# Scratch output of the duplicate-destination search in the edge phase of a raw Bass two-layer GNN kernel

A Trainium2 kernel in raw Bass, reviewed for correctness before it was run.

## The reference

~~~python
import numpy as np
import jax
import jax.numpy as jnp
def _softmax(x, axis=-1):
    return jax.nn.softmax(x, axis=axis)
def _gelu(x):
    return jax.nn.gelu(x, approximate=True)
def _silu(x):
    return jax.nn.silu(x)
def _sigmoid(x):
    return jax.nn.sigmoid(x)
def _layernorm(x, axis=-1, eps=1e-05):
    m = jnp.mean(x, axis=axis, keepdims=True)
    v = jnp.var(x, axis=axis, keepdims=True)
    return (x - m) / jnp.sqrt(v + eps)
def _scatter_add(tgt, idx, src, axis=0):
    return tgt.at[idx].add(src)
def _segment_sum(src, seg, n):
    return jax.ops.segment_sum(src, seg, n)
kernel_name = 'mk_gnn_preln_d2_gnn_r64_f84491'
def setup_inputs(seed: int=0):
    np.random.seed(seed)
    _w = jnp.asarray
    def _rec_inputs():
        import jax
        import jax.numpy as jnp
        _gk = jax.random.key(seed)
        x = -0.0001006 + 1 * jax.random.normal(jax.random.fold_in(_gk, 1), (100000, 96), jnp.float32)
        src = jax.random.randint(jax.random.fold_in(_gk, 2), (50000,), 0, 100000, jnp.int32)
        dst = jnp.minimum((100000 * jax.random.uniform(jax.random.fold_in(_gk, 3), (50000,)) ** 2.0).astype(jnp.int32), 99999)
        _o = jnp.argsort(dst, stable=True)
        src = src[_o]
        dst = dst[_o]
        edge_attr_96 = 5.93493e-05 + 1.00006 * jax.random.normal(jax.random.fold_in(_gk, 11), (50000, 96), jnp.float32)
        return (x, src, dst, edge_attr_96)
    x, src, dst, edge_attr_96 = _rec_inputs()
    def _L0_gnn_setup():
        import jax, jax.numpy as jnp
        import numpy as np
        N_NODES = 50000
        N_EDGES = 12500
        D = 96
        LN_EPS = 1e-05
        def _layer(h, src, dst, norm, n_nodes, W, b, g, be):
            h = h @ W
            msg = h[src] * norm[:, None]
            h = jax.ops.segment_sum(msg, dst, num_segments=n_nodes) + b
            h = jnp.tanh(h)
            mu = jnp.mean(h, axis=-1, keepdims=True)
            var = jnp.mean(jnp.square(h - mu), axis=-1, keepdims=True)
            h = (h - mu) * jax.lax.rsqrt(var + LN_EPS)
            return h * g + be
        key = jax.random.key(seed)
        ks = jax.random.split(key, 4)
        x = jax.random.normal(ks[0], (N_NODES, D), dtype=jnp.float32)
        edge_index = jax.random.randint(ks[1], (2, N_EDGES), 0, N_NODES, dtype=jnp.int64)
        scale = 1.0 / np.sqrt(D)
        W0 = jax.random.normal(ks[2], (D, D), dtype=jnp.float32) * scale
        W1 = jax.random.normal(ks[3], (D, D), dtype=jnp.float32) * scale
        b0 = jnp.zeros((D,), jnp.float32)
        b1 = jnp.zeros((D,), jnp.float32)
        g0 = jnp.ones((D,), jnp.float32)
        g1 = jnp.ones((D,), jnp.float32)
        be0 = jnp.zeros((D,), jnp.float32)
        be1 = jnp.zeros((D,), jnp.float32)
        return {'x': x, 'edge_index': edge_index, 'W0': W0, 'b0': b0, 'g0': g0, 'be0': be0, 'W1': W1, 'b1': b1, 'g1': g1, 'be1': be1}
    _L0_gnn_all = _L0_gnn_setup()
    _L0_gnn_in = {k: v for k, v in _L0_gnn_all.items() if k in ('W0', 'b0', 'g0', 'be0', 'W1', 'b1', 'g1', 'be1')}
    del _L0_gnn_all
    def _L1_gnn_setup():
        import jax, jax.numpy as jnp
        import numpy as np
        N_NODES = 50000
        N_EDGES = 12500
        DIM = 96
        key = jax.random.key(seed)
        k = jax.random.split(key, 6)
        x = jax.random.normal(k[0], (N_NODES, DIM), dtype=jnp.float32)
        edge_index = jax.random.randint(k[1], (2, N_EDGES), 0, N_NODES, dtype=jnp.int64)
        edge_attr = jax.random.normal(k[2], (N_EDGES, DIM), dtype=jnp.float32)
        scale = 1.0 / np.sqrt(DIM)
        W1 = jax.random.normal(k[3], (DIM, DIM), dtype=jnp.float32) * scale
        b1 = jnp.zeros((DIM,), dtype=jnp.float32)
        W2 = jax.random.normal(k[4], (DIM, DIM), dtype=jnp.float32) * scale
        b2 = jnp.zeros((DIM,), dtype=jnp.float32)
        return {'x': x, 'edge_index': edge_index, 'edge_attr': edge_attr, 'W1': W1, 'b1': b1, 'W2': W2, 'b2': b2}
    _L1_gnn_all = _L1_gnn_setup()
    _L1_gnn_in = {k: v for k, v in _L1_gnn_all.items() if k in ('W1', 'b1', 'W2', 'b2')}
    del _L1_gnn_all
    return {'x': x, 'src': src, 'dst': dst, 'edge_attr_96': edge_attr_96, 'L0_gnn_W0': _L0_gnn_in['W0'], 'L0_gnn_b0': _L0_gnn_in['b0'], 'L0_gnn_g0': _L0_gnn_in['g0'], 'L0_gnn_be0': _L0_gnn_in['be0'], 'L0_gnn_W1': _L0_gnn_in['W1'], 'L0_gnn_b1': _L0_gnn_in['b1'], 'L0_gnn_g1': _L0_gnn_in['g1'], 'L0_gnn_be1': _L0_gnn_in['be1'], 'L1_gnn_W1': _L1_gnn_in['W1'], 'L1_gnn_b1': _L1_gnn_in['b1'], 'L1_gnn_W2': _L1_gnn_in['W2'], 'L1_gnn_b2': _L1_gnn_in['b2']}
def reference(x, src, dst, edge_attr_96, L0_gnn_W0, L0_gnn_b0, L0_gnn_g0, L0_gnn_be0, L0_gnn_W1, L0_gnn_b1, L0_gnn_g1, L0_gnn_be1, L1_gnn_W1, L1_gnn_b1, L1_gnn_W2, L1_gnn_b2):
    import jax
    import jax.numpy as jnp
    def _L0_gnn_ref(x, edge_index, W0, b0, g0, be0, W1, b1, g1, be1):
        import jax, jax.numpy as jnp
        import numpy as np
        N_NODES = 50000
        N_EDGES = 12500
        D = 96
        LN_EPS = 1e-05
        def _layer(h, src, dst, norm, n_nodes, W, b, g, be):
            h = h @ W
            msg = h[src] * norm[:, None]
            h = jax.ops.segment_sum(msg, dst, num_segments=n_nodes) + b
            h = jnp.tanh(h)
            mu = jnp.mean(h, axis=-1, keepdims=True)
            var = jnp.mean(jnp.square(h - mu), axis=-1, keepdims=True)
            h = (h - mu) * jax.lax.rsqrt(var + LN_EPS)
            return h * g + be
        n = x.shape[0]
        loops = jnp.arange(n, dtype=edge_index.dtype)
        src = jnp.concatenate([edge_index[0], loops])
        dst = jnp.concatenate([edge_index[1], loops])
        deg = jax.ops.segment_sum(jnp.ones(src.shape, x.dtype), dst, num_segments=n)
        dis = jax.lax.rsqrt(deg)
        norm = dis[src] * dis[dst]
        h = _layer(x, src, dst, norm, n, W0, b0, g0, be0)
        h = _layer(h, src, dst, norm, n, W1, b1, g1, be1)
        return h
    def _L1_gnn_ref(x, edge_index, edge_attr, W1, b1, W2, b2):
        import jax, jax.numpy as jnp
        import numpy as np
        N_NODES = 50000
        N_EDGES = 12500
        DIM = 96
        src = edge_index[0]
        dst = edge_index[1]
        msg = jax.nn.relu(x[src] + edge_attr)
        aggr = jax.ops.segment_sum(msg, dst, num_segments=x.shape[0])
        h = x + aggr
        h = jax.nn.relu(h @ W1 + b1) @ W2 + b2
        return x + jax.nn.relu(h)
    edge_index = jnp.stack([src, dst])
    h = jnp.maximum(_layernorm(x, axis=-1), 0.0)
    x = x + _L0_gnn_ref(h, edge_index, L0_gnn_W0, L0_gnn_b0, L0_gnn_g0, L0_gnn_be0, L0_gnn_W1, L0_gnn_b1, L0_gnn_g1, L0_gnn_be1)
    h = jnp.maximum(_layernorm(x, axis=-1), 0.0)
    x = x + _L1_gnn_ref(h, edge_index, edge_attr_96, L1_gnn_W1, L1_gnn_b1, L1_gnn_W2, L1_gnn_b2)
    return x
_drawn_inputs = setup_inputs
def setup_inputs(seed=0):
    import zlib
    import numpy as np
    out = dict(_drawn_inputs(seed))
    spreads = {'L0_gnn_b0': (0.0, 0.1),
     'L0_gnn_g0': (1.0, 0.2),
     'L0_gnn_be0': (0.0, 0.1),
     'L0_gnn_b1': (0.0, 0.1),
     'L0_gnn_g1': (1.0, 0.2),
     'L0_gnn_be1': (0.0, 0.1),
     'L1_gnn_b1': (0.0, 0.388),
     'L1_gnn_b2': (0.0, 0.1)}
    factors = {}
    for name, (base, spread) in spreads.items():
        noise = np.random.default_rng([zlib.crc32(name.encode()), seed]).standard_normal(out[name].shape)
        drawn = base * np.exp(spread * noise) if base else spread * noise
        out[name] = jnp.asarray(drawn.astype(out[name].dtype))
    for name, factor in factors.items():
        out[name] = (out[name] * factor).astype(out[name].dtype)
    return out
~~~

## The kernel before

This version failed with a data race:

~~~text
RaceCondition: Single-core race (core 0)
WRITE(junk) without proper synchronization with prior op WRITE(junk) which is DVE instruction #2291, but this WRITE is only synchronized with DVE instructions through #2285.
Prior Instruction I-1609 : DVE TensorScalarPtr out=[dt.float32@junk_set:[[500, 125], [1, 500]], dt.float32@earlier0_set:[[4, 125], [1, 1]]] in=[dt.float32@dst_row0_set:[[500, 125], [1, 500]], dt.float32@dst_f_set:R[DVE_tmp_1586][[400, 125], [1, 1]], dt.float32@before_set:[[2000, 125], [1, 500]]] op0=AluOpType.is_equal reverse0=False op1=AluOpType.mult reverse1=False apply_transpose=False is_tensor_scalar_addr=False is_scalar_tensor_tensor=True is_tensor_tensor_scan=False negate_second_output=False 
Current Instruction I-1610 : DVE TensorScalarPtr out=[dt.float32@junk_set:[[500, 125], [1, 500]], dt.float32@earlier0_set+1:[[4, 125], [1, 1]]] in=[dt.float32@dst_row0_set:[[500, 125], [1, 500]], dt.float32@dst_f_set:R[DVE_tmp_1593][[400, 125], [1, 1]], dt.float32@before_set+500:[[2000, 125], [1, 500]]] op0=AluOpType.is_equal reverse0=False op1=AluOpType.mult reverse1=False apply_transpose=False is_tensor_scalar_addr=False is_scalar_tensor_tensor=True is_tensor_tensor_scan=False negate_second_output=False 
~~~

~~~python
from contextlib import ExitStack
import concourse.bass as bass
from concourse import mybir
def gnn_kernel(nc, x, src, dst, edge_attr, w0, b0, g0, be0, w1, b1, g1, be1, mw1, mb1, mw2, mb2, out):
    fp32, fp16, bf16, i32 = mybir.dt.float32, mybir.dt.float16, mybir.dt.bfloat16, mybir.dt.int32
    ALU = mybir.AluOpType
    ACT = mybir.ActivationFunctionType
    ds = bass.ds
    N, D = x.shape
    E = src.shape[0]
    P, S = 128, 8
    BLOCK = P * S
    BLOCKS = -(-N // BLOCK)
    PADDED = BLOCKS * BLOCK
    TAIL_P = (N - (BLOCKS - 1) * BLOCK) // S
    EP, U = 125, 4
    PER_P = E // EP
    GROUP = EP * U
    GROUPS = PER_P // U
    SPARE = PADDED
    COLS = BLOCKS * S
    HALF = COLS // 2
    EPS = 1e-5
    assert EP * PER_P == E and GROUPS * U == PER_P and TAIL_P * S == N - (BLOCKS - 1) * BLOCK
    assert BLOCKS % 2 == 0 and GROUPS % 2 == 0 and HALF <= 512
    table = nc.dram_tensor("table", (PADDED, D), fp32, kind="Internal").ap()
    accum = nc.dram_tensor("accum", (PADDED + GROUP, D), fp32, kind="Internal").ap()
    skip = nc.dram_tensor("skip", (PADDED, D), fp32, kind="Internal").ap()
    dst_rows = nc.dram_tensor("dst_rows", (GROUPS, GROUP), fp32, kind="Internal").ap()
    def rows(t, blk, parts=P):
        return t[ds(blk * BLOCK, parts * S), :].rearrange("(p s) d -> p (s d)", s=S)
    def steps(eng, count, unroll, base, stages, peel=0):
        lags = [lag for lag, _ in stages]
        lo, hi = min(lags), max(lags)
        first = max(-(-hi // unroll), peel)
        last = (count - 1 + lo) // unroll
        def run(turn, at, k0):
            for j in range(unroll):
                for lag, stage in stages:
                    slot, q = (j - lag) % unroll, (j - lag) // unroll
                    if k0 is None:
                        n = at + q if q else at
                        stage(n, slot, n * unroll + (slot - base * unroll))
                    elif 0 <= k0 + j - lag < count:
                        stage(turn + base + q, slot, k0 + j - lag)
        for turn in range(lo // unroll, first):
            run(turn, None, turn * unroll)
        with eng.Fori(base + first, base + last) as at:
            run(None, at, None)
        for turn in range(last, -(-(count + hi) // unroll)):
            run(turn, None, turn * unroll)
    ctx = ExitStack()
    with ctx:
        def sb(name, shape, dt=fp32):
            return ctx.enter_context(nc.sbuf_tensor(name, shape, dt))
        def sbs(name, n, shape, dt=fp32):
            return [sb(f"{name}{i}", shape, dt) for i in range(n)]
        def sem(name):
            return ctx.enter_context(nc.semaphore(name))
        def sems(name, n=2):
            return [sem(f"{name}{i}") for i in range(n)]
        ident = sb("ident", [P, P])
        neg_half = sb("neg_half", [P, 1])
        w0a, w1a, mw2a = (sb(n, [D + 1, D]) for n in ("w0a", "w1a", "mw2a"))
        mw1s = sb("mw1s", [D, D])
        mb1s = sb("mb1s", [D, 1])
        gains = [sb("gain0", [P, D]), sb("gain1", [P, D])]
        shifts = [sb("shift0", [P, D]), sb("shift1", [P, D])]
        dis = sb("dis", [P, COLS])
        deg = sb("deg", [P, COLS])
        src_i = sb("src_i", [EP, PER_P], i32)
        dst_i = sb("dst_i", [EP, PER_P], i32)
        dst_f = sb("dst_f", [EP, PER_P])
        dst_sp = sb("dst_sp", [EP, PER_P])
        row_i = sb("row_i", [EP, PER_P], i32)
        part_i = sb("part_i", [EP, PER_P], i32)
        high_i = sb("high_i", [EP, PER_P], i32)
        low_i = sb("low_i", [EP, PER_P], i32)
        part_f = sb("part_f", [EP, PER_P])
        col_f = sb("col_f", [EP, PER_P])
        count_up = sb("count_up", [EP, COLS], fp16)
        hot = sbs("hot", 2, [EP, U, P + COLS], bf16)
        spare_f = sb("spare_f", [EP, U])
        place = sb("place", [EP, GROUP])
        before = sb("before", [EP, U, GROUP])
        zeros = sb("zeros", [EP, U * D])
        src_slot = sbs("src_slot", 2, [EP, U], i32)
        row_slot = sbs("row_slot", 2, [EP, U], i32)
        dst_row = sbs("dst_row", 2, [P, GROUP])
        same = sbs("same", 2, [EP, U, GROUP])
        junk = sb("junk", [EP, GROUP])
        earlier = sbs("earlier", 2, [EP, U])
        chosen = sbs("chosen", 2, [EP, U])
        got = sbs("got", 2, [EP, U, D])
        attr = sbs("attr", 2, [EP, U, D])
        message = sbs("message", 2, [EP, U, D])
        summed = sbs("summed", 2, [EP, U, D])
        x_in = sbs("x_in", 4, [P, S, D])
        a_in = sbs("a_in", 2, [P, S, D])
        scaled = sbs("scaled", 2, [P, S, D])
        turned = sbs("turned", 2, [D + 1, BLOCK])
        hidden = sbs("hidden", 2, [D + 1, BLOCK])
        tanhs = sbs("tanhs", 2, [P, S, D])
        normed = sbs("normed", 2, [P, S, D])
        gained = sbs("gained", 2, [P, S, D])
        shifted = sbs("shifted", 2, [P, S, D])
        x1 = sbs("x1", 2, [P, S, D])
        h_out = sbs("h_out", 4, [P, S, D])
        x_plus_h = sbs("x_plus_h", 2, [P, S, D])
        stats = sbs("stats", 4, [P, S, 6])
        mean2, mdiff, m2sum, mdiff2, var, rstd, ln_a, ln_b = (
            sbs(n, 4, [P, S]) for n in ("mean2", "mdiff", "m2sum", "mdiff2", "var", "rstd", "ln_a", "ln_b"))
        dis_slot = sbs("dis_slot", 2, [P, S])
        stats2 = sbs("stats2_", 2, [P, S, 6])
        mean2b, mdiffb, m2sumb, mdiff2b, varb, rstdb, ln_a2, ln_b2 = (
            sbs(n, 2, [P, S]) for n in ("mean2b", "mdiffb", "m2sumb", "mdiff2b", "varb", "rstdb", "ln_a2", "ln_b2"))
        ps = [ctx.enter_context(nc.psum_tensor(f"ps{i}", [P, 2, 512], fp32)) for i in range(4)]
        HS = S // 2 * D
        edges_in = sem("edges_in")
        weights_in = sem("weights_in")
        spare_zeroed = sem("spare_zeroed")
        consts_ready = sem("consts_ready")
        fill = sem("fill")
        ones_ready = sem("ones_ready")
        index_ready = sem("index_ready")
        index_step = sem("index_step")
        dst_rows_out = sem("dst_rows_out")
        hot_ready = sems("hot_ready")
        hot_used = sems("hot_used")
        deg_counted = sem("deg_counted")
        deg_ready = sem("deg_ready")
        dis_ready = sem("dis_ready")
        p0_x = sems("p0_x", 4)
        p0_step = sems("p0_step", 4)
        p0_var = sems("p0_var", 4)
        p0_rstd = sems("p0_rstd", 4)
        p0_ab = sems("p0_ab", 4)
        p0_applied = sems("p0_applied", 4)
        p0_stored = sems("p0_stored", 4)
        c_in, c_scaled, c_turned, c_evicted, c_mm, c_tanh = (
            sems(n) for n in ("c_in", "c_scaled", "c_turned", "c_evicted", "c_mm", "c_tanh"))
        c_step, c_var, c_rstd, c_ab, c_applied, c_gained, c_out, c_stored = (
            sems(n) for n in ("c_step", "c_var", "c_rstd", "c_ab", "c_applied", "c_gained", "c_out", "c_stored"))
        d_x, d_shifted, d_x1, d_step, d_var, d_rstd, d_ab, d_skip, d_skip_stored = (
            sems(n) for n in ("d_x", "d_shifted", "d_x1", "d_step", "d_var", "d_rstd", "d_ab", "d_skip", "d_skip_stored"))
        m_in, m_skip, m_turned, m_evicted, m_mm1, m_hidden, m_mm2, m_out, m_stored = (
            sems(n) for n in ("m_in", "m_skip", "m_turned", "m_evicted", "m_mm1", "m_hidden", "m_mm2", "m_out", "m_stored"))
        e_begun = sem("e_begun")
        e_row, e_same, e_rows, e_step, e_src, e_got, e_mm, e_summed, e_added, e_attr, e_msg = (
            sems(n) for n in ("e_row", "e_same", "e_rows", "e_step", "e_src", "e_got", "e_mm", "e_summed",
                              "e_added", "e_attr", "e_msg"))
        BT = BLOCKS // 2
        GT = GROUPS // 2
        P0_USES = [len(range(j, BLOCKS, 4)) for j in range(4)]
        def scatters_done(eng, r):
            for j in range(2):
                eng.wait_ge(e_added[j], 16 * U * GT * (r + 1))
        block = ctx.enter_context(nc.Block())
        @block.sync
        def _(sp):
            sp.dma_start(dst_i[:, :], dst.rearrange("(p c) -> p c", p=EP)).then_inc(edges_in, 16)
            sp.dma_start(src_i[:, :], src.rearrange("(p c) -> p c", p=EP)).then_inc(edges_in, 16)
            for tile, w, b in ((w0a, w0, b0), (w1a, w1, b1), (mw2a, mw2, mb2)):
                sp.dma_start(tile[0:D, :], w).then_inc(weights_in, 16)
                sp.dma_start(tile[D:D + 1, :], b.rearrange("(a d) -> a d", a=1)).then_inc(weights_in, 16)
            sp.dma_start(mw1s[:, :], mw1).then_inc(weights_in, 16)
            sp.dma_start(mb1s[:, :], mb1.rearrange("(d a) -> d a", a=1)).then_inc(weights_in, 16)
            for tile, v in ((gains[0], g0), (gains[1], g1), (shifts[0], be0), (shifts[1], be1)):
                sp.dma_start(tile[:, :], v.rearrange("(a d) -> a d", a=1).to_broadcast([P, D])).then_inc(weights_in, 16)
            sp.wait_ge(consts_ready, 1)
            sp.dma_start(accum[SPARE:SPARE + GROUP, :].rearrange("(p u) d -> p (u d)", u=U),
                         zeros[:, :]).then_inc(spare_zeroed, 16)
            sp.wait_ge(index_step, 1)
            sp.dma_start(dst_rows.rearrange("g (p u) -> p g u", u=U),
                         dst_f[:, :].rearrange("p (g u) -> p g u", u=U)).then_inc(dst_rows_out, 16)
            def load_x0(n, j, blk):
                sp.wait_ge(p0_applied[j], n)
                parts = TAIL_P if isinstance(blk, int) and blk == BLOCKS - 1 else P
                sp.dma_start(x_in[j][0:parts, :, :].rearrange("p s d -> p (s d)"),
                             rows(x, blk, parts)).then_inc(p0_x[j], 16)
            steps(sp, BLOCKS, 4, 0, [(0, load_x0)])
            sp.wait_ge(dst_rows_out, 16)
            for r in range(3):
                def load_row(n, j, g):
                    sp.wait_ge(e_same[j], n)
                    if r == 0:
                        sp.wait_ge(e_rows[j], n)
                    sp.dma_start(dst_row[j][:, :], dst_rows[ds(g, 1), :].to_broadcast([P, GROUP])
                                 ).then_inc(e_row[j], 16)
                def load_attr(n, j, g):
                    sp.wait_ge(e_msg[j], n - 2 * GT)
                    sp.dma_start(attr[j][:, :, :].rearrange("p u d -> p (u d)"),
                                 edge_attr.rearrange("(p c) d -> p (c d)", p=EP)[:, ds(g * (U * D), U * D)]
                                 ).then_inc(e_attr[j], 16)
                steps(sp, GROUPS, 2, r * GT, [(0, load_row)] + ([(0, load_attr)] if r == 2 else []))
                scatters_done(sp, r)
                if r < 2:
                    def load_accum(n, j, blk):
                        sp.wait_ge(c_scaled[j], n)
                        sp.dma_start(a_in[j][:, :, :].rearrange("p s d -> p (s d)"),
                                     rows(accum, blk)).then_inc(c_in[j], 16)
                    def load_x(n, j, blk):
                        sp.wait_ge(d_shifted[j], n - BT)
                        parts = TAIL_P if isinstance(blk, int) and blk == BLOCKS - 1 else P
                        sp.dma_start(x_in[j][0:parts, :, :].rearrange("p s d -> p (s d)"),
                                     rows(x, blk, parts)).then_inc(d_x[j], 16)
                    steps(sp, BLOCKS, 2, r * BT, [(0, load_accum)] + ([(0, load_x)] if r == 1 else []))
                else:
                    for j in range(2):
                        sp.wait_ge(d_skip_stored[j], 16 * BT)
                    def load_last(n, j, blk):
                        sp.wait_ge(m_turned[j], n)
                        sp.dma_start(a_in[j][:, :, :].rearrange("p s d -> p (s d)"),
                                     rows(accum, blk)).then_inc(m_in[j], 16)
                        sp.wait_ge(m_out[j], n)
                        sp.dma_start(x_in[j][:, :, :].rearrange("p s d -> p (s d)"),
                                     rows(skip, blk)).then_inc(m_skip[j], 16)
                    steps(sp, BLOCKS, 2, 0, [(0, load_last)])
        @block.gpsimd
        def _(pool):
            pool.memset(zeros[:, :], 0.0)
            pool.memset(neg_half[:, :], -0.5)
            pool.memset(ident[:, :], 0.0).then_inc(fill, 1)
            pool.iota(count_up[:, :], [[1, COLS]], base=0, channel_multiplier=0, allow_small_or_imprecise_dtypes=True)
            pool.iota(place[:, :], [[1, GROUP]], base=0, channel_multiplier=-U, allow_small_or_imprecise_dtypes=True)
            pool.iota(spare_f[:, :], [[EP, U]], base=SPARE, channel_multiplier=1, allow_small_or_imprecise_dtypes=True)
            pool.wait_ge(fill, 1)
            pool.affine_select(out=ident[:, :], in_=ident[:, :], compare_op=ALU.not_equal, fill=1.0,
                               base=0, pattern=[[-1, P]], channel_multiplier=1).then_inc(consts_ready, 1)
            pool.wait_ge(deg_ready, 1)
            pool.tensor_tensor(dis[:, :], deg[:, :], neg_half[:, :].to_broadcast([P, COLS]), ALU.pow
                               ).then_inc(dis_ready, 1)
            def power(var_ready, var_t, rstd_t, rstd_ready):
                def stage(n, j, blk):
                    pool.wait_ge(var_ready[j], n + 1)
                    pool.tensor_tensor(rstd_t[j][:, :], var_t[j][:, :], neg_half[:, :].to_broadcast([P, S]),
                                       ALU.pow).then_inc(rstd_ready[j], 1)
                return stage
            steps(pool, BLOCKS, 4, 0, [(0, power(p0_var, var, rstd, p0_rstd))])
            for r in range(3):
                if r == 0:
                    pool.wait_ge(spare_zeroed, 16)
                    for j in range(4):
                        pool.wait_ge(p0_stored[j], 32 * P0_USES[j])
                else:
                    for j in range(2):
                        pool.wait_ge(c_stored[j], 32 * BT * r)
                def scatter(n, j, g):
                    pool.wait_ge(e_summed[j], n + 1)
                    pool.wait_ge(e_rows[j], n + 1)
                    pool.wait_ge(e_added[1 - j], 16 * U * (n + j))
                    pool.sem_inc(e_begun, 1)
                    for u in range(U):
                        pool.indirect_dma_start(
                            out=accum[:, :], out_offset=bass.IndirectOffsetOnAxis(ap=row_slot[j][:, u:u + 1], axis=0),
                            in_=summed[j][:, u, :], in_offset=None, compute_op=ALU.add).then_inc(e_added[j], 16)
                def gather(n, j, g):
                    pool.wait_ge(e_src[j], n + 1)
                    pool.sem_inc(e_begun, 1)
                    for u in range(U):
                        pool.indirect_dma_start(
                            out=got[j][:, u, :], out_offset=None, in_=table[:, :],
                            in_offset=bass.IndirectOffsetOnAxis(ap=src_slot[j][:, u:u + 1], axis=0)
                        ).then_inc(e_got[j], 16)
                steps(pool, GROUPS, 2, r * GT, [(0, scatter), (-2, gather)])
                if r == 2:
                    continue
                last_pass = r == 1
                def gain(n, j, blk):
                    pool.wait_ge(c_applied[j], n + 1)
                    pool.wait_ge(c_out[j], n)
                    pool.tensor_tensor(gained[j][:, :, :], normed[j][:, :, :],
                                       gains[r][:, :].unsqueeze(1).to_broadcast([P, S, D]), ALU.mult
                                       ).then_inc(c_gained[j], 1)
                def shift_x(n, j, blk):
                    pool.wait_ge(d_x[j], 16 * (n + 1 - BT))
                    pool.wait_ge(c_out[j], n)
                    pool.tensor_tensor(shifted[j][:, :, :], x_in[j][:, :, :],
                                       shifts[1][:, :].unsqueeze(1).to_broadcast([P, S, D]), ALU.add
                                       ).then_inc(d_shifted[j], 1)
                def add_skip(n, j, blk):
                    pool.wait_ge(d_x1[j], n + 1 - BT)
                    pool.wait_ge(d_skip_stored[j], 16 * (n - BT))
                    pool.tensor_tensor(x_plus_h[j][:, :, :], x1[j][:, :, :], h_out[j][:, :, :], ALU.add
                                       ).then_inc(d_skip[j], 1)
                def power_d(n, j, blk):
                    pool.wait_ge(d_var[j], n + 1 - BT)
                    pool.tensor_tensor(rstdb[j][:, :], varb[j][:, :], neg_half[:, :].to_broadcast([P, S]),
                                       ALU.pow).then_inc(d_rstd[j], 1)
                if last_pass:
                    stages = [(4, add_skip), (0, power(c_var, var, rstd, c_rstd)), (1, gain), (1, shift_x), (2, power_d)]
                else:
                    stages = [(0, power(c_var, var, rstd, c_rstd)), (1, gain)]
                steps(pool, BLOCKS, 2, r * BT, stages)
        @block.vector
        def _(dve):
            for j in range(2):
                dve.memset(turned[j][D:D + 1, :], 1.0)
                dve.memset(hidden[j][D:D + 1, :], 1.0).then_inc(ones_ready, 1)
            dve.wait_ge(edges_in, 32)
            dve.tensor_copy(dst_f[:, :], dst_i[:, :]).then_inc(index_step, 1)
            dve.tensor_scalar(part_i[:, :], dst_i[:, :], 3, P - 1, ALU.arith_shift_right, ALU.bitwise_and)
            dve.tensor_scalar(high_i[:, :], dst_i[:, :], 10, 3, ALU.arith_shift_right, ALU.logical_shift_left)
            dve.tensor_scalar(low_i[:, :], dst_i[:, :], S - 1, None, ALU.bitwise_and).then_inc(index_step, 1)
            dve.wait_ge(index_step, 2)
            dve.tensor_copy(part_f[:, :], part_i[:, :])
            dve.tensor_tensor(col_f[:, :], high_i[:, :], low_i[:, :], ALU.add).then_inc(index_step, 1)
            dve.wait_ge(consts_ready, 1)
            dve.tensor_tensor(dst_sp[:, :].rearrange("p (g u) -> p g u", u=U),
                              dst_f[:, :].rearrange("p (g u) -> p g u", u=U),
                              spare_f[:, :].unsqueeze(1).to_broadcast([EP, GROUPS, U]), ALU.subtract)
            for u in range(U):
                dve.tensor_scalar(before[:, u, :], place[:, :], float(u), None, ALU.is_lt).then_inc(index_ready, 1)
            dve.wait_ge(index_step, 3)
            def one_hot(n, j, g):
                dve.wait_ge(hot_used[j], n)
                for u in range(U):
                    dve.tensor_scalar(hot[j][:, u, 0:P], count_up[:, 0:P], part_f[:, ds(g * U + u, 1)], None,
                                      ALU.is_equal)
                    last = dve.tensor_scalar(hot[j][:, u, P:P + COLS], count_up[:, :], col_f[:, ds(g * U + u, 1)],
                                             None, ALU.is_equal)
                last.then_inc(hot_ready[j], 1)
            steps(dve, GROUPS, 2, 0, [(0, one_hot)])
            dve.wait_ge(deg_counted, 1)
            dve.tensor_scalar(deg[:, :].rearrange("p (h c) -> p h c", h=2), ps[0][:, :, 0:HALF], 1.0, None,
                              ALU.add).then_inc(deg_ready, 1)
            def variance(st, m2, md, ms, md2, va, step, waits, src_t, var_ready):
                def stage(n, j, blk, k=0):
                    s = step[j]
                    for i in range(S):
                        last = dve.bn_stats(st[j][:, i, :], src_t[j][:, i, :])
                    last.then_inc(s, 1)
                    dve.wait_ge(s, 3 * (n - k) + 1)
                    dve.tensor_tensor(m2[j][:, :], st[j][:, :, 1], st[j][:, :, 4], ALU.add)
                    dve.scalar_tensor_tensor(out=ms[j][:, :], in0=st[j][:, :, 2], scalar=EPS * D,
                                             in1=st[j][:, :, 5], op0=ALU.add, op1=ALU.add)
                    dve.tensor_tensor(md[j][:, :], st[j][:, :, 1], st[j][:, :, 4], ALU.subtract).then_inc(s, 1)
                    dve.wait_ge(s, 3 * (n - k) + 2)
                    dve.scalar_tensor_tensor(out=md2[j][:, :], in0=md[j][:, :], scalar=0.25, in1=md[j][:, :],
                                             op0=ALU.mult, op1=ALU.mult).then_inc(s, 1)
                    dve.wait_ge(s, 3 * (n - k) + 3)
                    dve.scalar_tensor_tensor(out=va[j][:, :], in0=ms[j][:, :], scalar=1.0 / D, in1=md2[j][:, :],
                                             op0=ALU.mult, op1=ALU.add).then_inc(var_ready[j], 1)
                return stage
            var0 = variance(stats, mean2, mdiff, m2sum, mdiff2, var, p0_step, None, x_in, p0_var)
            def stats0(n, j, blk):
                dve.wait_ge(p0_x[j], 16 * (n + 1))
                var0(n, j, blk)
            def scales0(n, j, blk):
                dve.wait_ge(p0_rstd[j], n + 1)
                dve.wait_ge(p0_applied[j], n)
                dve.tensor_tensor(ln_a[j][:, :], rstd[j][:, :], dis[:, ds(blk * S, S)], ALU.mult
                                  ).then_inc(p0_ab[j], 1)
                dve.wait_ge(p0_ab[j], 2 * n + 1)
                dve.scalar_tensor_tensor(out=ln_b[j][:, :], in0=mean2[j][:, :], scalar=-0.5, in1=ln_a[j][:, :],
                                         op0=ALU.mult, op1=ALU.mult).then_inc(p0_ab[j], 1)
            dve.wait_ge(dis_ready, 1)
            steps(dve, BLOCKS, 4, 0, [(0, stats0), (1, scales0)])
            dve.wait_ge(index_ready, U)
            for r in range(3):
                def compare(n, j, g):
                    dve.wait_ge(e_row[j], 16 * (n + 1))
                    dve.wait_ge(e_mm[j], n)
                    for u in range(U):
                        last = dve.tensor_scalar(same[j][:, u, :], dst_row[j][0:EP, :], dst_f[:, ds(g * U + u, 1)],
                                                 None, ALU.is_equal)
                    last.then_inc(e_same[j], 1)
                def choose(n, j, g):
                    for u in range(U):
                        last = dve.scalar_tensor_tensor(
                            out=junk[:, :], in0=dst_row[j][0:EP, :], scalar=dst_f[:, ds(g * U + u, 1)],
                            in1=before[:, u, :], op0=ALU.is_equal, op1=ALU.mult, accum_out=earlier[j][:, u:u + 1])
                    last.then_inc(e_step[j], 1)
                    dve.wait_ge(e_step[j], 3 * n + 1)
                    dve.scalar_tensor_tensor(out=chosen[j][:, :], in0=earlier[j][:, :], scalar=0.0,
                                             in1=dst_sp[:, ds(g * U, U)], op0=ALU.is_equal, op1=ALU.mult
                                             ).then_inc(e_step[j], 1)
                    dve.wait_ge(e_step[j], 3 * n + 2)
                    dve.tensor_tensor(row_i[:, ds(g * U, U)], chosen[j][:, :], spare_f[:, :], ALU.add
                                      ).then_inc(e_step[j], 1)
                    dve.wait_ge(e_step[j], 3 * n + 3)
                def take_rows(n, j, g):
                    dve.wait_ge(e_added[j], 16 * U * n)
                    dve.tensor_scalar(row_slot[j][:, :], row_i[:, ds(g * U, U)], 0.0, None, ALU.add).then_inc(e_rows[j], 1)
                def add_attr(n, j, g):
                    dve.wait_ge(e_got[j], 16 * U * (n + 1))
                    dve.wait_ge(e_attr[j], 16 * (n + 1 - 2 * GT))
                    dve.tensor_tensor(message[j][:, :, :], got[j][:, :, :], attr[j][:, :, :], ALU.add
                                      ).then_inc(e_step[j], 1)
                    dve.wait_ge(e_step[j], n + 1 + GT)
                    dve.tensor_scalar(message[j][:, :, :], message[j][:, :, :], 0.0, None, ALU.max
                                      ).then_inc(e_msg[j], 1)
                stages = [(0, compare)]
                if r == 0:
                    stages.append((0, choose))
                stages.append((0, take_rows))
                if r == 2:
                    stages.append((0, add_attr))
                steps(dve, GROUPS, 2, r * GT, stages)
                if r == 2:
                    continue
                last_pass = r == 1
                def scale(n, j, blk):
                    dve.wait_ge(c_in[j], 16 * (n + 1))
                    dve.wait_ge(c_turned[j], n)
                    dve.tensor_tensor(scaled[j][:, :, :], a_in[j][:, :, :],
                                      dis[:, ds(blk * S, S)].unsqueeze(2).to_broadcast([P, S, D]), ALU.mult
                                      ).then_inc(c_scaled[j], 1)
                var1 = variance(stats, mean2, mdiff, m2sum, mdiff2, var, c_step, None, tanhs, c_var)
                def stats1(n, j, blk):
                    dve.wait_ge(c_tanh[j], n + 1)
                    var1(n, j, blk)
                def scales1(n, j, blk):
                    dve.wait_ge(c_rstd[j], n + 1)
                    dve.wait_ge(c_applied[j], n)
                    if last_pass:
                        dve.tensor_copy(ln_a[j][:, :], rstd[j][:, :]).then_inc(c_ab[j], 1)
                    else:
                        dve.tensor_scalar(dis_slot[j][:, :], dis[:, ds(blk * S, S)], 1.0, None, ALU.mult)
                        dve.tensor_tensor(ln_a[j][:, :], rstd[j][:, :], dis[:, ds(blk * S, S)], ALU.mult
                                          ).then_inc(c_ab[j], 1)
                    dve.wait_ge(c_ab[j], 2 * n + 1)
                    dve.scalar_tensor_tensor(out=ln_b[j][:, :], in0=mean2[j][:, :], scalar=-0.5, in1=ln_a[j][:, :],
                                             op0=ALU.mult, op1=ALU.mult).then_inc(c_ab[j], 1)
                def add_shift(n, j, blk):
                    dve.wait_ge(c_gained[j], n + 1)
                    dve.wait_ge(c_stored[j], 32 * n)
                    for i in range(S):
                        last = dve.scalar_tensor_tensor(out=h_out[j][:, i, :], in0=shifts[0][:, :],
                                                        scalar=dis_slot[j][:, i:i + 1], in1=gained[j][:, i, :],
                                                        op0=ALU.mult, op1=ALU.add)
                    last.then_inc(c_out[j], 1)
                var2 = variance(stats2, mean2b, mdiffb, m2sumb, mdiff2b, varb, d_step, None, x1, d_var)
                def residual(n, j, blk):
                    dve.wait_ge(c_gained[j], n + 1)
                    dve.wait_ge(d_shifted[j], n + 1 - BT)
                    dve.wait_ge(d_skip[j], n - BT)
                    dve.tensor_tensor(x1[j][:, :, :], gained[j][:, :, :], shifted[j][:, :, :], ALU.add
                                      ).then_inc(c_out[j], 1)
                    dve.wait_ge(c_out[j], n + 1)
                    var2(n, j, blk, k=BT)
                def scales2(n, j, blk):
                    dve.wait_ge(d_rstd[j], n + 1 - BT)
                    dve.wait_ge(d_x1[j], n - BT)
                    dve.tensor_copy(ln_a2[j][:, :], rstdb[j][:, :])
                    dve.scalar_tensor_tensor(out=ln_b2[j][:, :], in0=mean2b[j][:, :], scalar=-0.5,
                                             in1=rstdb[j][:, :], op0=ALU.mult, op1=ALU.mult).then_inc(d_ab[j], 1)
                if last_pass:
                    stages = [(-2, scale), (1, scales1), (0, stats1), (3, scales2), (2, residual)]
                else:
                    stages = [(-2, scale), (1, scales1), (0, stats1), (2, add_shift)]
                steps(dve, BLOCKS, 2, r * BT, stages)
            def finish(n, j, blk):
                dve.wait_ge(m_mm2[j], n + 1)
                dve.wait_ge(m_skip[j], 16 * (n + 1))
                dve.wait_ge(m_stored[j], 16 * n)
                dve.scalar_tensor_tensor(out=h_out[j][:, :, :].rearrange("p (h s) d -> p h (s d)", h=2),
                                         in0=ps[2 + j][:, :, 0:HS], scalar=0.0,
                                         in1=x_in[j][:, :, :].rearrange("p (h s) d -> p h (s d)", h=2),
                                         op0=ALU.max, op1=ALU.add).then_inc(m_out[j], 1)
            steps(dve, BLOCKS, 2, 0, [(0, finish)])
        @block.scalar
        def _(act):
            def apply0(n, j, blk):
                act.wait_ge(p0_ab[j], 2 * n + 2)
                act.wait_ge(p0_stored[j], 32 * n)
                for i in range(S):
                    last = act.activation(h_out[j][:, i, :], x_in[j][:, i, :], ACT.Relu,
                                          bias=ln_b[j][:, i:i + 1], scale=ln_a[j][:, i:i + 1])
                last.then_inc(p0_applied[j], 1)
            def store0(n, j, blk):
                act.wait_ge(p0_applied[j], n + 1)
                for t in (table, accum):
                    act.dma_start(rows(t, blk), h_out[j][:, :, :].rearrange("p s d -> p (s d)")
                                  ).then_inc(p0_stored[j], 16)
            steps(act, BLOCKS, 4, 0, [(2, store0), (1, apply0)])
            for r in range(3):
                def take_src(n, j, g):
                    act.wait_ge(e_mm[j], n)
                    act.copy(src_slot[j][:, :], src_i[:, ds(g * U, U)]).then_inc(e_src[j], 1)
                def evict_sums(n, j, g):
                    act.wait_ge(e_mm[j], n + 1)
                    act.wait_ge(e_added[j], 16 * U * n)
                    act.copy(summed[j][:, :, :].rearrange("p u d -> p (u d)"), ps[j][0:EP, 0, 0:U * D]
                             ).then_inc(e_summed[j], 1)
                steps(act, GROUPS, 2, r * GT, [(-2, take_src), (0, evict_sums)])
                if r == 2:
                    continue
                last_pass = r == 1
                def evict(n, j, blk):
                    act.wait_ge(c_turned[j], n + 1)
                    act.wait_ge(c_mm[j], n)
                    act.copy(turned[j][0:D, :].rearrange("p (h c) -> p h c", h=2), ps[j][0:D, :, :]
                             ).then_inc(c_evicted[j], 1)
                def tanh(n, j, blk):
                    act.wait_ge(c_mm[j], n + 1)
                    act.wait_ge(c_applied[j], n)
                    act.activation(tanhs[j][:, :, :].rearrange("p (h s) d -> p h (s d)", h=2),
                                   ps[2 + j][:, :, 0:HS], ACT.Tanh).then_inc(c_tanh[j], 1)
                def apply(n, j, blk):
                    act.wait_ge(c_ab[j], 2 * n + 2)
                    act.wait_ge(c_gained[j], n)
                    for i in range(S):
                        last = act.activation(normed[j][:, i, :], tanhs[j][:, i, :], ACT.Identity,
                                              bias=ln_b[j][:, i:i + 1], scale=ln_a[j][:, i:i + 1])
                    last.then_inc(c_applied[j], 1)
                def apply2(n, j, blk):
                    act.wait_ge(d_ab[j], n + 1 - BT)
                    act.wait_ge(c_stored[j], 32 * n)
                    act.wait_ge(d_skip[j], n - BT)
                    for i in range(S):
                        last = act.activation(h_out[j][:, i, :], x1[j][:, i, :], ACT.Relu,
                                              bias=ln_b2[j][:, i:i + 1], scale=ln_a2[j][:, i:i + 1])
                    last.then_inc(d_x1[j], 1)
                def store(n, j, blk):
                    if last_pass:
                        act.wait_ge(d_x1[j], n + 1 - BT)
                    else:
                        act.wait_ge(c_out[j], n + 1)
                    for t in (table, accum):
                        act.dma_start(rows(t, blk), h_out[j][:, :, :].rearrange("p s d -> p (s d)")
                                      ).then_inc(c_stored[j], 16)
                def store_skip(n, j, blk):
                    act.wait_ge(d_skip[j], n + 1 - BT)
                    act.dma_start(rows(skip, blk), x_plus_h[j][:, :, :].rearrange("p s d -> p (s d)")
                                  ).then_inc(d_skip_stored[j], 16)
                if last_pass:
                    stages = [(4, store), (5, store_skip), (-1, evict), (0, tanh), (1, apply), (3, apply2)]
                else:
                    stages = [(3, store), (-1, evict), (0, tanh), (1, apply)]
                steps(act, BLOCKS, 2, r * BT, stages)
            def evict_last(n, j, blk):
                act.wait_ge(m_turned[j], n + 1)
                act.wait_ge(m_mm1[j], n)
                act.copy(turned[j][0:D, :].rearrange("p (h c) -> p h c", h=2), ps[0][0:D, :, :]
                         ).then_inc(m_evicted[j], 1)
            def hide(n, j, blk):
                act.wait_ge(m_mm1[j], n + 1)
                act.wait_ge(m_mm2[j], n)
                act.activation(hidden[j][0:D, :].rearrange("p (h c) -> p h c", h=2), ps[1][0:D, :, :],
                               ACT.Relu, bias=mb1s[:, :]).then_inc(m_hidden[j], 1)
            def store_out(n, j, blk):
                act.wait_ge(m_out[j], n + 1)
                parts = TAIL_P if isinstance(blk, int) and blk == BLOCKS - 1 else P
                act.dma_start(rows(out, blk, parts), h_out[j][0:parts, :, :].rearrange("p s d -> p (s d)")
                              ).then_inc(m_stored[j], 16)
            steps(act, BLOCKS, 2, 0, [(2, store_out), (0, hide), (-1, evict_last)])
            for j in range(2):
                act.wait_ge(m_stored[j], 16 * BT)
        @block.tensor
        def _(pe):
            def count(n, j, g):
                pe.wait_ge(hot_ready[j], n + 1)
                for u in range(U):
                    for h in range(2):
                        last = pe.matmul(ps[0][:, h, 0:HALF], hot[j][:, u, 0:P],
                                         hot[j][:, u, P + h * HALF:P + (h + 1) * HALF],
                                         start=isinstance(g, int) and g == 0 and u == 0,
                                         stop=isinstance(g, int) and g == GROUPS - 1 and u == U - 1)
                last.then_inc(hot_used[j], 1)
                if isinstance(g, int) and g == GROUPS - 1:
                    pe.wait_ge(hot_used[j], n + 1)
                    pe.sem_inc(deg_counted, 1)
            steps(pe, GROUPS, 2, 0, [(0, count)], peel=1)
            pe.wait_ge(weights_in, 16 * 12)
            pe.wait_ge(ones_ready, 2)
            pe.wait_ge(consts_ready, 1)
            for r in range(3):
                def sums(n, j, g):
                    pe.wait_ge(e_same[j], n + 1)
                    if r == 2:
                        pe.wait_ge(e_msg[j], n + 1 - 2 * GT)
                        rhs = message
                    else:
                        pe.wait_ge(e_got[j], 16 * U * (n + 1))
                        rhs = got
                    pe.wait_ge(e_summed[j], n)
                    for i in range(U):
                        for u in range(U):
                            last = pe.matmul(ps[j][0:EP, 0, i * D:(i + 1) * D],
                                             same[j][:, u, :].rearrange("p (q i) -> p i q", i=U)[:, i, :],
                                             rhs[j][:, u, :], start=u == 0, stop=u == U - 1)
                    last.then_inc(e_mm[j], 1)
                steps(pe, GROUPS, 2, r * GT, [(0, sums)])
                if r == 2:
                    continue
                wa = (w0a, w1a)[r]
                def turn(n, j, blk):
                    pe.wait_ge(c_scaled[j], n + 1)
                    pe.wait_ge(c_evicted[j], n)
                    for i in range(S):
                        last = pe.transpose(ps[j][0:D, i // 4, (i % 4) * P:(i % 4 + 1) * P],
                                            scaled[j][:, i, :], ident[:, :])
                    last.then_inc(c_turned[j], 1)
                def project(n, j, blk):
                    pe.wait_ge(c_evicted[j], n + 1)
                    pe.wait_ge(c_tanh[j], n)
                    for i in range(S):
                        last = pe.matmul(ps[2 + j][:, i // 4, (i % 4) * D:(i % 4 + 1) * D],
                                         turned[j][:, i * P:(i + 1) * P], wa[:, :], start=True, stop=True)
                    last.then_inc(c_mm[j], 1)
                steps(pe, BLOCKS, 2, r * BT, [(-1, turn), (0, project)])
            def hide_mm(n, j, blk):
                pe.wait_ge(m_evicted[j], n + 1)
                pe.wait_ge(m_hidden[1 - j], n + j)
                for h in range(2):
                    last = pe.matmul(ps[1][0:D, h, :], mw1s[:, :], turned[j][0:D, h * 512:(h + 1) * 512],
                                     start=True, stop=True)
                last.then_inc(m_mm1[j], 1)
            def turn_last(n, j, blk):
                pe.wait_ge(m_in[j], 16 * (n + 1))
                pe.wait_ge(m_evicted[1 - j], n + j)
                for i in range(S):
                    last = pe.transpose(ps[0][0:D, i // 4, (i % 4) * P:(i % 4 + 1) * P],
                                        a_in[j][:, i, :], ident[:, :])
                last.then_inc(m_turned[j], 1)
            def project_last(n, j, blk):
                pe.wait_ge(m_hidden[j], n + 1)
                pe.wait_ge(m_out[j], n)
                for i in range(S):
                    last = pe.matmul(ps[2 + j][:, i // 4, (i % 4) * D:(i % 4 + 1) * D],
                                     hidden[j][:, i * P:(i + 1) * P], mw2a[:, :], start=True, stop=True)
                last.then_inc(m_mm2[j], 1)
            steps(pe, BLOCKS, 2, 0, [(0, hide_mm), (-1, turn_last), (0, project_last)])
_INS = ['x', 'src', 'dst', 'edge_attr_96', 'L0_gnn_W0', 'L0_gnn_b0', 'L0_gnn_g0', 'L0_gnn_be0', 'L0_gnn_W1',
        'L0_gnn_b1', 'L0_gnn_g1', 'L0_gnn_be1', 'L1_gnn_W1', 'L1_gnn_b1', 'L1_gnn_W2', 'L1_gnn_b2']
def kernel(**inputs):
    import numpy as np
    import concourse.bacc as bacc
    from concourse.bass_utils import run_bass_kernel_spmd
    nc = bacc.Bacc("TRN2", target_bir_lowering=False, num_devices=1)
    arrays, args = {}, []
    for name in _INS:
        a = np.ascontiguousarray(inputs[name])
        arrays[f"in_{name}"] = a
        args.append(nc.dram_tensor(f"in_{name}", a.shape, mybir.dt.from_np(a.dtype), kind="ExternalInput").ap())
    x = inputs["x"]
    args.append(nc.dram_tensor("out_0", x.shape, mybir.dt.float32, kind="ExternalOutput").ap())
    gnn_kernel(nc, *args)
    return run_bass_kernel_spmd(nc, [arrays], core_ids=[0]).results[0]["out_0"]
~~~

## The change

The first edge pass finds, for each of 500 edges in a group, whether an earlier edge has the same destination, using four compare-and-multiply instructions whose useful result is `accum_out`. Their elementwise result is scratch, and all four used to write one `junk` tile. The tile now has one slice per `u`, so the four back-to-back instructions write disjoint bytes. It is held in bf16 to limit the extra SBUF, since its values are only 0 and 1.

~~~diff
--- before.py
+++ after.py
@@ -87,9 +87,9 @@
         src_slot = sbs("src_slot", 2, [EP, U], i32)
         row_slot = sbs("row_slot", 2, [EP, U], i32)
         dst_row = sbs("dst_row", 2, [P, GROUP])
         same = sbs("same", 2, [EP, U, GROUP])
-        junk = sb("junk", [EP, GROUP])
+        junk = sb("junk", [EP, U, GROUP], bf16)
         earlier = sbs("earlier", 2, [EP, U])
         chosen = sbs("chosen", 2, [EP, U])
         got = sbs("got", 2, [EP, U, D])
         attr = sbs("attr", 2, [EP, U, D])
@@ -367,9 +367,9 @@
                     last.then_inc(e_same[j], 1)
                 def choose(n, j, g):
                     for u in range(U):
                         last = dve.scalar_tensor_tensor(
-                            out=junk[:, :], in0=dst_row[j][0:EP, :], scalar=dst_f[:, ds(g * U + u, 1)],
+                            out=junk[:, u, :], in0=dst_row[j][0:EP, :], scalar=dst_f[:, ds(g * U + u, 1)],
                             in1=before[:, u, :], op0=ALU.is_equal, op1=ALU.mult, accum_out=earlier[j][:, u:u + 1])
                     last.then_inc(e_step[j], 1)
                     dve.wait_ge(e_step[j], 3 * n + 1)
                     dve.scalar_tensor_tensor(out=chosen[j][:, :], in0=earlier[j][:, :], scalar=0.0,
~~~

## The check

The check is the build for the chip, then a run in the instruction-level simulator with its race detector on. The run must end, and the outputs must be finite and agree with the reference within bounds. The ways it can end:

A. it passes
B. a data race: two accesses to the same memory (SBUF, PSUM or DRAM) that nothing orders, a PSUM bank conflict among them
C. a semaphore race: a wait that different increments can meet, or an increment or clear that is not ordered with a wait and can change what the wait sees
D. deadlock or hang: instructions wait on each other for ever, whether the build finds the cycle, the simulator stops, or the run times out
E. NaN or inf turns up in an output or on the way
F. wrong values: finite, but they differ from the reference by more than the check allows
G. a read of memory that was never written or still holds another tile's data, or an access out of bounds
H. the build refuses the kernel: no space, an operand or instruction that the hardware rules do not allow, or a check of the builder such as low-precision accumulation
I. the chip stops the program with an error

## The review, before the run

**The changed tile.** `out=junk[:, u, :]` gives the four writes of one group disjoint bytes. The next group writes the same slices, but only after `dve.wait_ge(e_step[j], 3 * n + 3)`, whose increment comes from a DVE instruction after all four. The reported write-after-write is closed within a group and across groups.

**Space and dtype.** `junk` grows from 2000 to 4000 bytes per partition. All SBUF tiles sum to about 183,000 bytes, under the roughly 208 KiB usable. `earlier` stays fp32 and sums 0/1 values. A builder objection to a bf16 main output beside an fp32 accumulator is a small residual risk.

**Edge pass, checked.**
- `same[j]` is rewritten after `e_mm[j] >= n`, and `dst_row[j]` after `e_same` and `e_rows`.
- `got[j]` and `src_slot[j]` are reused after `e_mm`. `summed[j]` and `row_slot[j]` are reused after `e_added[j] >= 64n`.
- `e_step` ends pass 0 at 150 per slot. Pass 2 waits for `n + 1 + GT`, which is 151 at n = 100, so the counts agree.
- Scatter groups are serialised by `e_added[1 - j] >= 16 * U * (n + j)`. The four DMAs of a group hit distinct rows, because later duplicates go to rows `SPARE + 125u + p`. A detector that treats `accum[:, :]` as one region would still object.
- The four PSUM groups in `ps[j]` bank 0 run one after another, so `start` spoils no open sum.

**Block pass r = 0.** SP issues only `load_accum`, and the lags resolve. One same-engine write-after-read rests on program order alone: `add_shift(n, j)` reads `dis_slot[j]`, and `scales1(n+1, j)` rewrites it in the next step. DVE is in order, so this is probably accepted.

**Numerics.** The degree, the `dis` factors, the bn_stats merge (0.25·δ², EPS·D folded in), the ones-row bias and the skip sum match the reference. Tail blocks reuse finite stale rows.

**Block pass r = 1: least trust.** SP now alternates two loads in one in-order queue: `[(0, load_accum)] + ([(0, load_x)] if r == 1 else [])`. The order is accum 0, x 0, accum 1, x 1, accum 2, x 2, accum 3. `load_x` waits on `sp.wait_ge(d_shifted[j], n - BT)`. Block 2 has n = BT + 1, so x 2 needs `d_shifted[0] >= 1`, which is `shift_x` of block 0.

The other engines then stand as follows:
- **DVE step 1** begins with `scale` of block 3, because `(-2, scale)` is listed first. It waits for `c_in[1] >= 16 * 51`. Pass 0 left 16·49, block 1 makes 16·50, and only accum 3 gives 16·51.
- **SP** reaches accum 3 only after passing x 2, so it needs `shift_x(0)`.
- **Pool step 1** runs `power(1)`, `gain(0)`, `shift_x(0)` in that order. `power(1)` waits for `c_var[1] >= BT + 1 = 50`. Pass 0 left 49, so it needs `stats1(1)`.
- **DVE** issues `stats1(1)` in step 1, after `scale(3)`.

The cycle is scale(3) → accum 3 → x 2 → shift_x(0) → power(1) → stats1(1) → scale(3). No other instruction increments `d_shifted[0]`, `c_var[1]` or `c_in[1]`. The wait does not depend on timing. These stages all fall in prologue turns on DVE and Pool, and SP's loop keeps the same order. `x_in` has four tiles, but this pass uses two, so there is no slack.

The old run stopped in the first `choose` of pass 0, so it never reached this point. With `junk` repaired, the run should continue through pass 0 and stop in the second block pass. The main alternatives are an earlier race report on `dis_slot` or on the four unordered scatters.

Chances: A 3%, B 16%, C 2%, D 72%, E 1%, F 2%, G 1%, H 2%, I 1%.

Forecast: D.

## The result

The version failed with a data race.

~~~text
RaceCondition: Single-core race (core 0)
WRITE(dis_slot0) without proper synchronization with prior op READ(dis_slot0) which is DVE instruction #3437, but this WRITE is only synchronized with DVE instructions through #3436.
Prior Instruction I-1838 : DVE TensorScalarPtr wait:S[c_stored0]>=R[DVE_tmp_1835] out=[dt.float32@h_out0_set:[[768, 128], [1, 96]]] in=[dt.float32@shift0_set:[[96, 128], [1, 96]], dt.float32@dis_slot0_set:[[8, 128], [1, 1]], dt.float32@gained0_set:[[768, 128], [1, 96]]] op0=AluOpType.mult reverse0=False op1=AluOpType.add reverse1=False apply_transpose=False is_tensor_scalar_addr=False is_scalar_tensor_tensor=True is_tensor_tensor_scan=False negate_second_output=False 
Current Instruction I-1859 : DVE TensorScalarPtr out=[dt.float32@dis_slot0_set:[[8, 128], [1, 8]]] in=[dt.float32@dis_set:R[DVE_tmp_1866][[784, 128], [1, 8]], 1] op0=AluOpType.mult reverse0=False op1=AluOpType.bypass reverse1=False apply_transpose=False is_tensor_scalar_addr=False is_scalar_tensor_tensor=False is_tensor_tensor_scan=False negate_second_output=False 
~~~

## The repair

A later version passed the same check. Against the failing version:

~~~diff
--- before.py
+++ after.py
@@ -204,7 +204,7 @@
                         parts = TAIL_P if isinstance(blk, int) and blk == BLOCKS - 1 else P
                         sp.dma_start(x_in[j][0:parts, :, :].rearrange("p s d -> p (s d)"),
                                      rows(x, blk, parts)).then_inc(d_x[j], 16)
-                    steps(sp, BLOCKS, 2, r * BT, [(0, load_accum)] + ([(0, load_x)] if r == 1 else []))
+                    steps(sp, BLOCKS, 2, r * BT, [(0, load_accum)] + ([(2, load_x)] if r == 1 else []))
                 else:
                     for j in range(2):
                         sp.wait_ge(d_skip_stored[j], 16 * BT)
@@ -416,6 +416,7 @@
                     if last_pass:
                         dve.tensor_copy(ln_a[j][:, :], rstd[j][:, :]).then_inc(c_ab[j], 1)
                     else:
+                        dve.wait_ge(c_out[j], n)
                         dve.tensor_scalar(dis_slot[j][:, :], dis[:, ds(blk * S, S)], 1.0, None, ALU.mult)
                         dve.tensor_tensor(ln_a[j][:, :], rstd[j][:, :], dis[:, ds(blk * S, S)], ALU.mult
                                           ).then_inc(c_ab[j], 1)
~~~

## Which parts matter

Each of these was run through the same check:

- only the part of the repair at lines 207 to 207 (from `steps(sp, BLOCKS, 2, r * BT, [(0, load_accum)] + ([(0, load_x)] if r =`) of the failing version: failed with a data race, as before
- only the part of the repair at lines 419 to 419 (from `dve.tensor_scalar(dis_slot[j][:, :], dis[:, ds(blk * S, S)], 1.0, None`) of the failing version: deadlocked ("DeadlockException: Deadlock detected! / simulate(): machine quiescent with 6 timeline(s) still parked — deadlock: /   core 0 I-2204: parked on SemWait { wait: SyncWait { sync_type: semaphore, id: 145, ant_name: Some("c_in1"), wait_mode: sem_ge_imm, wait_value: Some(816), wait_reg: None }, receive_overhead_ns: 11 }")

## Why

**The fault.** `dis_slot[j]` is written and read by the Vector engine, and no semaphore orders a read before the next write. The failing pass is block pass r = 0, whose stage list is `[(-2, scale), (1, scales1), (0, stats1), (2, add_shift)]`. Step k therefore runs `scale(k+2)`, `scales1(k-1)`, `stats1(k)`, `add_shift(k-2)`.

For even k, `add_shift(k-2)` reads `scalar=dis_slot[j][:, i:i + 1]` from slot 0 at the end of step k. Step k+1 then runs `scales1(k)`, which overwrites the same tile with `dve.tensor_scalar(dis_slot[j][:, :], dis[:, ds(blk * S, S)], 1.0, None, ALU.mult)`. The read comes first in code order, with `scale` between them except for k = 95 to 97, where no block is left to scale.

Before that write, `scales1(k)` waits on two semaphores only:
- `c_applied[j] >= n` says that block k-2 was normalised. That is upstream of `add_shift(k-2)`.
- `c_rstd[j] >= n + 1` comes from Pool, which waited on `c_var[j]`, the last increment of `stats1(k)`. In step k, `stats1(k)` stands directly before `add_shift(k-2)`.

So the ordering reaches up to the start of `add_shift` and stops there. This fits the message: the prior read is #3437, with a `c_stored0` wait and no column offset, so it is the i = 0 instruction. The write is ordered only through #3436. The other seven reads are equally unordered. Completion of `add_shift` is announced on `c_out[j]`, which `scales1` never waits for.

These lines are unchanged by the `junk` edit. That edit did its job: the `junk` race is gone, and the later version passes with the new tile kept. The run simply got far enough to meet the next fault.

**The repair.** `dve.wait_ge(c_out[j], n)` removes the reported race. `c_out[j]` rises once per `add_shift`. For block k, n = k // 2, so the wait passes only when blocks up to k-2 of that slot are finished. Those were issued at least a step earlier, so the wait cannot block itself. It adds a real order, not an exemption. It sits in the `else` branch because r = 1 does not use `dis_slot`.

The change of `load_x` from lag 0 to lag 2 has nothing to do with this race: applied alone, the check still reports a data race. It cures a second fault behind it. With only the `c_out` wait, the run deadlocks on `c_in1` at 816 = 16·51. Only `scale` waits on `c_in`, and 16·(n + 1) = 816 gives n = 50 = BT + 1, slot 1, block 3 of pass r = 1.

The waiter is `scale(3)`, the first stage of DVE step 1, ahead of `stats1(1)`. The holder is SP, whose order is accum 2, x 2, accum 3. x 2 waits for `shift_x(0)`, which on Pool stands behind `power(1)`, which needs `stats1(1)`. With lag 2, SP issues x 2 after accum 4, so accum 3 is free and the cycle opens.

The instruction numbers pin the pair. Counting Vector instructions without the waits, #2291 is the first `choose` of group 0, which agrees with the opening report; carried on, #3436 is the last instruction of `stats1(2)` and #3437 the first of `add_shift(0)`. The write is therefore in `scales1(2)`, on the first trip of the loop.

**Not settled.** The printed deadlock text names one of six parked timelines, so the rest of that cycle is read from the code.

## On a chip

No run above shows harm on a chip. The VectorE skill page measures stale data for a same-engine read-after-write with no semaphore, but gives no measurement for a write-after-read, and here a whole `scale` instruction stands between the last read and the write in all but the last three blocks of the pass. Damage therefore looks unlikely, but that is an inference; what is certain is that the checker demands an order the code did not state.

## The review in hindsight

The review found the exact place and waved it through: "One same-engine write-after-read rests on program order alone", then "DVE is in order, so this is probably accepted." What the detector accepts was assumed, not checked.

The opening failure had already pointed to the answer. Both `junk` writes were consecutive DVE instructions in program order, and the tool still complained that the second was "only synchronized with DVE instructions through #2285". The code points the same way for a read after a write: `scales1` waits on its own `c_ab[j]` before using `ln_a[j]`. Following `c_out[j]` to its waiters would have shown none in `scales1`.

The forecast D then rested on a fault that comes later in execution order. Block pass r = 0 runs before r = 1, so a `dis_slot` report had to come first. The deadlock itself was real: the run with only the `c_out` wait parks on `c_in1` at 816, the 16·51 worked out in the review. The race was named as a main alternative inside B at 16%. The doubt about the four unordered scatters did not materialise, since the later version passes with them unchanged.

## What to carry to other kernels

When a race report involves two Vector instructions, take it that this detector gives no credit for program order alone between them, and re-read every tile that the engine reads or writes and later rewrites. For each such tile, find the semaphore raised by the last reader or writer, or by a later compute instruction of the same engine, and check that the next writer waits for it, directly or through another engine, at a count that covers that access, or, if both are on the Vector engine, that an explicit drain stands between them. When several faults are found, rank them by where execution meets them first. Clearing one report does not show that the rest of the run is clean.
